# A change to a kernel

A Trainium2 kernel in raw Bass. Each change is traced through the code before it is run; then its result is given, and at the end why.

## The inputs

From the reference program:

~~~python
kernel_name = 'mk_adj_resnorm_d2_adj_r2_3f2e95'
~~~

The reference program's inputs, by name, type and shape:

~~~text
x: float32 [64, 128, 384]
adj: float32 [64, 128, 128]
L0_gnn_Wl: float32 [2, 384, 384]
L0_gnn_bl: float32 [2, 384]
L0_gnn_Ws: float32 [2, 384, 384]
L0_gnn_bs: float32 [2, 384]
L0_gnn_Wr: float32 [2, 384, 384]
L0_gnn_br: float32 [2, 384]
L0_gnn_ln_w: float32 [2, 384]
L0_gnn_ln_b: float32 [2, 384]
L1_gnn_wq: float32 [384, 384]
L1_gnn_bq: float32 [384]
L1_gnn_wk: float32 [384, 384]
L1_gnn_bk: float32 [384]
L1_gnn_wv: float32 [384, 384]
L1_gnn_bv: float32 [384]
L1_gnn_wo: float32 [384, 384]
L1_gnn_bo: float32 [384]
L1_gnn_w1: float32 [384, 1536]
L1_gnn_b1: float32 [1536]
L1_gnn_w2: float32 [1536, 384]
L1_gnn_b2: float32 [384]
L1_gnn_alpha1: float32 [384]
L1_gnn_gamma1: float32 [384]
L1_gnn_alpha2: float32 [384]
L1_gnn_gamma2: float32 [384]
~~~

## The kernel

This version passes the check below. Parts that the changes do not touch are left out, as marked.

~~~python
from contextlib import ExitStack
import concourse.bass as bass
from concourse import mybir
ALU = mybir.AluOpType
ACT = mybir.ActivationFunctionType
# ... lines 6 to 12 stand in the diff
    LN_EPS_OUT = 1e-5
    ATTN_EPS = 1e-10
    TEMPER_INV = float(D) ** -0.5
    RING = 4
    L, R, SELF = 0, 1, 2
    GAIN, SHIFT = 3, 4
    with ExitStack() as ctx:
        def sb(name, shape, dt=F32):
            return ctx.enter_context(nc.sbuf_tensor(name, shape, dt))
        def sem(name):
            return ctx.enter_context(nc.semaphore(name))
        masks = sb("a_masks", [128, 2, 128])
        w_raw = [sb(f"a_w_raw{m}", [128, KC * D]) for m in range(3)]
# ... lines 26 to 32 stand in the diff
        hT_lo = [sb(f"a_hT_lo{l}", [128, KC, 128], F32R) for l in range(N_LAYER)]
        neg_max = sb("a_neg_max", [128, 1])
        exp_bias = sb("a_exp_bias", [128, 1])
        expo = sb("a_expo", [128, S])
        z_sum = sb("a_z_sum", [128, 1])
        e_adj = sb("a_e_adj", [128, S])
# ... lines 39 to 41 left out
        attn = sb("a_attn", [128, 2, S])
        diag_scr = sb("a_diag_scr", [128, S])
# ... lines 44 to 61 left out
        mv2 = sb("a_mv2", [128, 2])
        var_eps2 = sb("a_var_eps2", [128, 1])
# ... lines 64 to 70 stand in the diff
        p_aT = bank("a_p_aT")
        p_T = bank("a_p_T")
        p_hl, p_hs, p_hr = bank("a_p_hl"), bank("a_p_hs"), bank("a_p_hr")
        p_ctx = [bank("a_p_ctx0"), bank("a_p_ctx1")]
        s_const = sem("s_const")
# ... lines 76 to 82 stand in the diff
        s_t_hi = sem("s_t_hi")
        s_t_lo = sem("s_t_lo")
# ... lines 85 to 114 left out
        s_y = sem("s_y")
# ... lines 116 to 119 left out
        s_centred2 = sem("s_centred2")
        s_rstd2 = sem("s_rstd2")
# ... lines 122 to 128 stand in the diff
            return i * (2 * RING) + (2 * off - 1 + layer)
        def wait(eng, s, value):
            if not isinstance(value, int) or value > 0:
                eng.wait_ge(s, value)
        def steps(eng, half):
# ... lines 134 to 137 left out
            with eng.Fori(0, n_batch // RING - 2) as i:
# ... lines 139 to 147 left out
        def three_passes(eng, out, a, b, start, stop):
            a_hi, a_lo = a
            b_hi, b_lo = b
            eng.matmul(out, a_hi, b_hi, start=start, stop=False)
            eng.matmul(out, a_hi, b_lo, start=False, stop=False)
            return eng.matmul(out, a_lo, b_hi, start=False, stop=stop)
        def flat(ap):
            return ap.rearrange("p a b -> p (a b)")
# ... lines 156 to 160 left out
        def piece(j):
            m, k = divmod(j, KC)
            hi, lo = (part[:, k, :] for part in w_split[m])
            raw = w_raw[m % 3][:, k * D:(k + 1) * D]
            if m < 2:
                DH = D // H
# ... lines 167 to 172 stand in the diff
            eng.tensor_tensor(lo, raw, hi.bitcast(F32), ALU.subtract).then_inc(s_alo[j % 2], 1)
        with nc.Block() as block:
            @block.sync
            def _(sp):
                sp.dma_start(x_in[0][:, :], x[0]).then_inc(s_in[0], 16)
                sp.dma_start(w_raw[L][:, :], w_gcn[0, L]).then_inc(s_wload[L], 16)
                sp.dma_start(adj_in[0][:, :], adj[0]).then_inc(s_in[0], 16)
                sp.dma_start(w_raw[R][:, :], w_gcn[0, R]).then_inc(s_wload[R], 16)
                sp.dma_start(rows[0][:, :, :], rows_gcn[0]).then_inc(s_rows[0], 16)
                sp.dma_start(w_raw[SELF][:, :], w_gcn[0, SELF]).then_inc(s_wload[SELF], 16)
                for t in range(1, RING):
# ... lines 184 to 194 stand in the diff
                    sp.dma_start(x1[t], x1_out[slot % 2][:, :]).then_inc(s_free[slot % 2], 16)
                with sp.Fori(0, n_batch // RING - 1) as i:
                    for slot in range(RING):
                        done = i * RING + slot
                        sp.wait_ge(s_y, done + 1)
                        sp.dma_start(x_in[slot][:, :], x[done + RING]).then_inc(s_in[slot], 16)
                        sp.dma_start(adj_in[slot][:, :], adj[done + RING]).then_inc(s_in[slot], 16)
                        store(done, i, slot)
                sp.wait_ge(s_alo[0], 2)
                sp.wait_ge(s_alo[1], 1)
# ... lines 205 to 212 stand in the diff
                pool.wait_ge(s_const, 1)
                pool.affine_select(out=masks[:, 0, :], in_=masks[:, 0, :], compare_op=ALU.is_gt, fill=0.0,
# ... lines 215 to 217 left out
                for s in range(2):
                    pool.memset(x1_out[s][:, :], 0.0).then_inc(s_free[s], 16)
                for parts in w_split[0:2]:
                    for part in parts:
                        pool.memset(part[:, :, :].bitcast(F32), 0.0).then_inc(s_const, 1)
                def norm_scale(q):
                    wait(pool, s_normed, q - 1)
                    pool.wait_ge(s_var, q)
                    pool.tensor_tensor(rstd[:, :], var_eps[:, :], exponent[:, :], ALU.pow).then_inc(s_rstd, 1)
# ... lines 227 to 229 left out
                def norm_shift(q, src, i, off):
                    if src == 0:
                        pool.wait_ge(s_t, q + 1)
                    else:
                        wait(pool, s_y, i * RING + (off - 2))
# ... lines 235 to 237 left out
                def residual_scale(n):
                    wait(pool, s_x1, n - 1)
                    pool.wait_ge(s_var2, n)
                    pool.tensor_tensor(rstd2[:, :], var_eps2[:, :], exponent[:, :], ALU.pow).then_inc(s_rstd2, 1)
                def transposed_lo(n, layer_to):
                    pool.wait_ge(s_t_hi, n + 1)
                    wait(pool, s_p_hs, buffers_free(n))
                    pool.tensor_tensor(flat(hT_lo[layer_to][:, :, :]), flat(hT[layer_to][:, :, :]),
                                       flat(hT_hi[layer_to][:, :, :].bitcast(F32)), ALU.subtract).then_inc(s_t_lo, 1)
                def half(i, off, layer):
                    q = half_no(i, off, layer)
                    static = isinstance(i, int)
                    t = RING * i + off if static else None
                    first = static and t == 0
                    last = static and t == n_batch
                    src = 0 if static and q == 1 else 1 if last else 1 - layer
                    no_next = static and layer == 1 and t == n_batch - 1
                    if last:
                        transposed_lo(q, 1)
                    if last or (layer == 0 and not (static and t < 3)):
                        residual_scale(i * RING + (off - 2))
                    if not first:
# ... lines 260 to 262 left out
                    pool.tensor_tensor(hl_lo[:, :], hl[:, :], hl_hi[:, :].bitcast(F32), ALU.subtract).then_inc(s_hl_lo, 1)
                    late = static and q == 1
                    if first:
                        transposed_lo(1, 0)
                    elif not (last or no_next or late):
                        transposed_lo(q + 1, 1 - layer)
# ... lines 269 to 278 stand in the diff
                    for j in pieces_of(i, off, layer):
                        if j % 2 == 0:
                            low_piece(pool, j)
                    if late:
                        transposed_lo(2, 1)
                transposed_lo(0, 0)
# ... lines 285 to 293 stand in the diff
            def _(act):
                def transposed(n, layer_to, relu):
                    act.wait_ge(s_t, n + 1)
                    wait(act, s_p_hs, buffers_free(n))
                    act.activation(flat(hT[layer_to][:, :, :]), p_T[:, 0:D],
# ... lines 299 to 306 stand in the diff
                    q = half_no(i, off, layer)
                    static = isinstance(i, int)
                    t = RING * i + off if static else None
                    first = static and t == 0
                    last = static and t == n_batch
                    no_next = static and layer == 1 and t == n_batch - 1
                    if last:
                        transposed(q, 1, True)
                    late = static and q == 1
                    act.wait_ge(s_bias_exp, q + 1)
                    wait(act, s_attn, q)
# ... lines 318 to 323 stand in the diff
                    act.wait_ge(s_hl, q + 1)
                    wait(act, s_ctx, q)
                    act.activation(hl_hi[:, :], hl[:, :], ACT.Copy).then_inc(s_hl_hi, 1)
                    act.wait_ge(s_aT, q + 1)
                    act.activation(flat(aT_hi[:, :, :]), p_aT[:, 0:2 * S], ACT.Copy).then_inc(s_aT_hi, 1)
# ... lines 329 to 335 stand in the diff
                        transposed(2, 1, True)
                    if last or (layer == 0 and not (static and t < 3)):
                        write_x1(i, off - 3)
                    for j in pieces_of(i, off, layer):
                        act.wait_ge(s_wload[j // KC % 3], 16 * (N_LAYER + 1 + j // (3 * KC)))
# ... lines 341 to 343 left out
                def norm_apply(q):
                    act.wait_ge(s_mean, q)
                    wait(act, s_scaled, q - 1)
                    act.activation(normed[:, :], ctx_s[:, :], ACT.Identity, bias=neg_mean[:, 0:1]).then_inc(s_centred, 1)
                    act.wait_ge(s_rstd, q)
                    act.wait_ge(s_centred, q)
                    act.activation(normed[:, :], normed[:, :], ACT.Copy, scale=rstd[:, 0:1]).then_inc(s_normed, 1)
                def write_x1(i, off):
# ... lines 352 to 354 left out
                    act.wait_ge(s_free[slot], i * (16 * RING // 2) + 16 * (off // 2 + 1))
                    act.activation(x1_out[slot][:, :], y_res[:, :], ACT.Identity, bias=neg_mean2[:, 0:1]).then_inc(s_centred2, 1)
                    act.wait_ge(s_rstd2, n)
# ... lines 358 to 367 stand in the diff
                def scores_max(q):
                    dve.wait_ge(s_u, q + 1)
                    wait(dve, s_exp, q)
                    dve.tensor_reduce(neg_max[:, :], p_u[:, 0:S], AX.X, ALU.max, negate=True).then_inc(s_max, 1)
# ... lines 372 to 390 left out
                def residual(n, slot):
                    wait(dve, s_centred2, n - 1)
                    dve.wait_ge(s_o, n)
                    dve.scalar_tensor_tensor(out=y_res[:, :], in0=o_nat[:, :], scalar=0.0, in1=x_in[slot][:, :],
                                             op0=ALU.max, op1=ALU.add).then_inc(s_y, 1)
                def residual_stats(n):
                    dve.wait_ge(s_y, n)
# ... lines 398 to 410 left out
                def half(i, off, layer):
                    q = half_no(i, off, layer)
                    static = isinstance(i, int)
                    t = RING * i + off if static else None
                    first = static and t == 0
                    last = static and t == n_batch
                    no_next = static and layer == 1 and t == n_batch - 1
                    slot = (off - layer) % RING
                    if first:
                        dve.wait_ge(s_rows[0], 16)
                    elif static and q == 2:
                        dve.wait_ge(s_rows[1], 16)
                    outer = last or (layer == 0 and not (static and t < 3))
                    if first:
# ... lines 425 to 430 left out
                    dve.scalar_tensor_tensor(out=e_adj[:, :], in0=expo[:, :], scalar=1.0, in1=adj_in[slot][:, :],
# ... lines 432 to 434 left out
                    if not first:
                        context_sum(q, 0 if last else layer)
# ... lines 437 to 441 left out
                    if not first:
# ... lines 443 to 445 left out
                    if not first:
# ... lines 447 to 449 left out
                    dve.scalar_tensor_tensor(out=attn[:, :, :], in0=e_adj[:, :].unsqueeze(1).broadcast_to([128, 2, S]),
                                             scalar=r_den[:, 0:1], in1=masks[:, :, :],
                                             op0=ALU.mult, op1=ALU.mult).then_inc(s_attn, 1)
                    with_bias(q, layer, L, p_hl, s_p_hl, hl, s_hl_lo, s_hl)
                    if not first:
                        norm_mean(q)
                    wait(dve, s_diag, q)
                    dve.scalar_tensor_tensor(out=diag_scr[:, :], in0=e_adj[:, :], scalar=r_den[:, 0:1], in1=ident[:, :],
                                             op0=ALU.mult, op1=ALU.mult, accum_out=diag[:, 0:1]).then_inc(s_diag, 1)
# ... lines 459 to 464 stand in the diff
                    dve.wait_ge(s_hr_hi, q + 1)
                    wait(dve, s_ctx, q)
                    dve.tensor_tensor(hr_lo[:, :], hr[:, :], hr_hi[:, :].bitcast(F32), ALU.subtract).then_inc(s_hr_lo, 1)
                    if layer == 1 and not last and not (static and t < 2):
                        residual(i * RING + (off - 1), (off - 2) % RING)
                    with_bias(q, layer, SELF, p_hs, s_p_hs, hs, s_ctx_s, s_hs)
# ... lines 471 to 482 stand in the diff
                    dve.wait_ge(s_stats2, n)
# ... lines 484 to 496 stand in the diff
            def _(pe):
                def transposes(n, src):
                    wait(pe, s_t_full, n)
                    for k in range(KC):
                        mm = pe.transpose(p_T[:, k * 128:(k + 1) * 128], src[:, k * 128:(k + 1) * 128], ident[:, :])
                    mm.then_inc(s_t, 1)
                def scores(q, layer):
                    pe.wait_ge(s_t_full, q + 1)
                    wait(pe, s_exp, q)
                    for k in range(KC):
                        mm = pe.matmul(p_u[:, 0:S], hT[layer][:, k, :], hT[layer][:, k, :], start=(k == 0), stop=(k == KC - 1))
                    mm.then_inc(s_u, 1)
                pe.wait_ge(s_in[0], 32)
                transposes(0, x_in[0])
                scores(0, 0)
                def half(i, off, layer):
                    q = half_no(i, off, layer)
                    static = isinstance(i, int)
                    t = RING * i + off if static else None
                    first = static and t == 0
                    last = static and t == n_batch
                    no_next = static and layer == 1 and t == n_batch - 1
# ... lines 519 to 525 stand in the diff
                        return mm
                    if last:
# ... lines 528 to 530 left out
                    def next_transposes():
                        if first:
                            pe.wait_ge(s_in[1], 32)
                            transposes(1, x_in[1])
                        elif last or no_next:
# ... lines 536 to 539 left out
                        else:
                            nxt = off + 1
                            pe.wait_ge(s_in[nxt % RING], i * 32 + 32 * (nxt // RING + 1))
                            transposes(q + 1, x_in[nxt % RING])
                    pe.wait_ge(s_t_lo, q + 1)
                    wait(pe, s_hl, q)
                    project(p_hl, L).then_inc(s_p_hl, 1)
                    late = static and q == 1
# ... lines 548 to 550 left out
                    project(p_hr, R).then_inc(s_p_hr, 1)
                    pe.wait_ge(s_attn, q + 1)
                    wait(pe, s_aT_lo, q)
                    for a in range(2):
                        mm = pe.transpose(p_aT[:, a * 128:(a + 1) * 128], attn[:, a, :], ident[:, :])
                    mm.then_inc(s_aT, 1)
                    wait(pe, s_hs, q)
                    project(p_hs, SELF).then_inc(s_p_hs, 1)
                    if late:
                        next_transposes()
                    if first:
                        scores(1, 0)
                    elif not (last or no_next):
# ... lines 564 to 568 left out
                    three_passes(pe, p_ctx[par][:, 0:D], (aT_hi[:, 0, :], aT_lo[:, 0, :]), (hl_hi[:, :], hl_lo[:, :]),
                                 True, False)
# ... lines 571 to 577 stand in the diff
    NCH = H * HP // 128
    GB = 4
    NT = GB * S
    RMS_EPS = 1e-6
    SCALE = float(DH) ** -0.5
    XR = 4
    PERIOD = 2 * GB
    with ExitStack() as ctx:
        def sb(name, shape, dt=F32):
            return ctx.enter_context(nc.sbuf_tensor(name, shape, dt))
        def sem(name):
            return ctx.enter_context(nc.semaphore(name))
        (wq_hi, wq_lo), (wk_hi, wk_lo), (wv_hi, wv_lo), (wo_hi, wo_lo) = w_split
        w1_hi, w1_lo = w1_split
# ... lines 592 to 598 stand in the diff
        xT_hi = [sb(f"b_xT_hi{p}", [128, KC, NT], F32R) for p in range(2)]
        xT_lo = [sb(f"b_xT_lo{p}", [128, KC, NT], F32R) for p in range(2)]
        q_sb, k_sb = ([sb(f"b_{a}{p}", [128, NT]) for p in range(2)] for a in "qk")
        v_sb = [sb(f"b_v{p}", [128, GB, D]) for p in range(2)]
        prob = [sb(f"b_prob{p}", [128, 2, GB, S]) for p in range(2)]
# ... lines 604 to 606 left out
        pT_sb = sb("b_pT_sb", [128, 2 * GB, S])
# ... lines 608 to 617 left out
        p_q = ctx.enter_context(nc.psum_tensor("b_p_q", [128, NT], F32))
        p_k = ctx.enter_context(nc.psum_tensor("b_p_k", [128, NT], F32))
        p_s = ctx.enter_context(nc.psum_tensor("b_p_s", [128, 2, GB, S], F32))
        p_pT = ctx.enter_context(nc.psum_tensor("b_p_pT", [128, 2 * GB, S], F32))
        p_c = ctx.enter_context(nc.psum_tensor("b_p_c", [128, 512], F32))
        p_m = ctx.enter_context(nc.psum_tensor("b_p_m", [128, 512], F32))
        s_const = sem("b_s_const")
# ... lines 625 to 631 stand in the diff
        s_q, s_q_sb = sem("b_s_q"), sem("b_s_q_sb")
        s_k, s_k_sb = sem("b_s_k"), sem("b_s_k_sb")
# ... lines 634 to 645 left out
        s_y, s_sq, s_ms, s_rms = sem("b_s_y"), sem("b_s_sq"), sem("b_s_ms"), sem("b_s_rms")
        s_z, s_x2 = sem("b_s_z"), sem("b_s_x2")
        s_store = [sem(f"b_s_store{s}") for s in range(2)]
        class Item:
            def __init__(self, i, off):
                self.i, self.off = i, off
                self.static = isinstance(i, int)
                self.no = i * PERIOD + off
                self.exists = not self.static or 0 <= self.no < n_batch
# ... lines 655 to 657 left out
            def plus(self, d):
                return Item(self.i, self.off + d)
            def over(self, m):
                return self.i * (PERIOD // m) + self.off // m
        def wait(eng, s, value):
            if not isinstance(value, int) or value > 0:
                eng.wait_ge(s, value)
        def flat(ap):
            return ap.rearrange("p a b -> p (a b)")
        def t_bank(j):
            if j.static and j.no < 5:
                return (p_c, flat(p_pT[:, 0:GB, :]), flat(p_pT[:, GB:2 * GB, :]), flat(p_s[:, 0, :, :]), p_c)[j.no]
            return p_m
        LEAD, TAIL = 5, 7
        def steps(eng, step):
            for n in range(-LEAD, PERIOD):
                step(Item(0, n))
            with eng.Fori(1, n_batch // PERIOD - 1) as i:
# ... lines 676 to 679 left out
        def three_passes(eng, out, a, b, start, stop):
            a_hi, a_lo = a
            b_hi, b_lo = b
            eng.matmul(out, a_hi, b_hi, start=start, stop=False)
            eng.matmul(out, a_hi, b_lo, start=False, stop=False)
            return eng.matmul(out, a_lo, b_hi, start=False, stop=stop)
        COLS = w1.shape[2] // NT
        N_PIECE = KC * COLS
        def w1_piece(j):
            k, c = divmod(j, COLS)
            c = slice(c * NT, (c + 1) * NT)
            return w1[k][:, c], w1_hi[:, k, c], w1_lo[:, k, c]
        def piece_at(n):
            j = n.no - (n_batch - PERIOD) if n.static else -1
            return j if 0 <= j < N_PIECE else None
# ... lines 695 to 716 stand in the diff
                    if j.exists:
                        wait(sp, s_xbo, j.no - 1)
                        sp.dma_start(x_res[j.odd][:, :], x1[j.no]).then_inc(s_xr[j.odd], 16)
                    j = n.plus(-7)
                    if j.exists:
# ... lines 722 to 729 stand in the diff
                steps(sp, step)
                for s in range(2):
                    sp.wait_ge(s_store[s], 16 * (n_batch // 2))
            @block.gpsimd
            def _(pool):
                pool.memset(b_qk[:, :, :], 0.0).then_inc(s_const, 1)
                pool.wait_ge(s_small, 16 * 5)
                def step(n):
                    j = n.plus(-5)
                    if j.exists:
                        pool.wait_ge(s_xr[j.odd], j.over(2) * 16 + 16)
                        wait(pool, s_y, j.no - 1)
                        pool.tensor_tensor(x_bo[j.odd][:, :], x_res[j.odd][:, :], rows[:, 0, :],
                                           ALU.add).then_inc(s_xbo, 1)
                    j = n.plus(-6)
                    if j.exists:
                        pool.wait_ge(s_ms, j.no + 1)
                        pool.tensor_tensor(r_rms[:, :], mean_sq[:, :], exponent[:, :], ALU.pow).then_inc(s_rms, 1)
                        pool.wait_ge(s_z, j.no + 1)
                        wait(pool, s_store[j.odd], j.over(2) * 16)
                        pool.tensor_tensor(x2_out[j.odd][:, :], z[:, :], rows[:, 2, :], ALU.add).then_inc(s_x2, 1)
# ... lines 751 to 757 stand in the diff
                        wait(act, s_rsum, n.no - 1)
                    for b in range(GB):
# ... lines 760 to 763 left out
                def step(n):
                    j = n.plus(5)
                    if j.exists:
                        act.wait_ge(s_t, j.no + 1)
                        act.activation(xT_hi[j.par][:, :, j.sub * S:(j.sub + 1) * S],
                                       t_bank(j)[:, 0:D].rearrange("p (k n) -> p k n", k=KC), ACT.Copy).then_inc(s_t_hi, 1)
                    j = n.plus(-1)
                    if j.exists:
                        act.wait_ge(s_pT, j.no + 1)
                        act.activation(flat(pT_sb[:, :, :]), flat(p_pT[:, :, :]), ACT.Copy).then_inc(s_pT_sb, 1)
                    if n.exists:
                        exps(n, 0)
                    j = n.plus(-5)
                    if j.exists:
                        act.wait_ge(s_cT, j.no + 1)
# ... lines 779 to 784 stand in the diff
                    if n.exists:
                        exps(n, 1).then_inc(s_exp, 1)
                    j = n.plus(1)
                    if j.exists:
# ... lines 789 to 791 left out
                    j = n.plus(-5)
                    if j.exists:
                        act.wait_ge(s_y, j.no + 1)
# ... lines 795 to 797 left out
                    j = piece_at(n)
                    if j is not None:
                        act.wait_ge(s_wload[j % 2], 16 * (j // 2 + 1))
                        act.activation(w1_piece(j)[1], w1_raw[j % 2][:, :], ACT.Copy).then_inc(s_whi, 1)
# ... lines 802 to 811 stand in the diff
                        dve.wait_ge(s_adj[n.par], n.over(PERIOD) * (16 * GB) + 16 * GB)
                        wait(dve, s_pT, n.no - 1)
                        for h in range(2):
                            dve.wait_ge(s_sc, n.no * 2 + (h + 1))
                            dve.scalar_tensor_tensor(out=flat(prob[n.odd][:, h, :, :]), in0=flat(p_s[:, h, :, :]), scalar=SCALE,
                                                     in1=flat(adj_in[n.par][:, :, :]), op0=ALU.mult, op1=ALU.add)\
# ... lines 818 to 821 left out
                    j = n.plus(5)
                    if j.exists:
                        dve.wait_ge(s_t_hi, j.no + 1)
                        c = slice(j.sub * S, (j.sub + 1) * S)
                        dve.tensor_tensor(xT_lo[j.par][:, :, c], t_bank(j)[:, 0:D].rearrange("p (k n) -> p k n", k=KC),
                                          xT_hi[j.par][:, :, c].bitcast(F32), ALU.subtract).then_inc(s_t_lo, 1)
                    j = n.plus(-1)
                    if j.exists:
                        dve.wait_ge(s_exp, j.no + 1)
                        dve.reciprocal(flat(r_sum[j.odd][:, :, :]), flat(row_sum[j.odd][:, :, :])).then_inc(s_rsum, 1)
                    j = n.plus(-2)
                    if j.exists:
# ... lines 834 to 841 left out
                    j = n.plus(-5)
                    if j.exists:
                        dve.wait_ge(s_cT_hi, j.no + 1)
                        dve.tensor_tensor(cT_lo[:, :], p_m[:, 0:D], cT_hi[:, :].bitcast(F32), ALU.subtract).then_inc(s_cT_lo, 1)
                    j = n.plus(-6)
                    if j.exists:
# ... lines 848 to 854 left out
                    j = n.plus(-5)
                    if j.exists:
                        dve.wait_ge(s_xbo, j.no + 1)
                        dve.wait_ge(s_o, j.no + 1)
                        dve.tensor_tensor(y[j.odd][:, :], p_m[:, 0:D], x_bo[j.odd][:, :], ALU.add).then_inc(s_y, 1)
                    j = piece_at(n.plus(-1))
                    if j is not None:
                        dve.wait_ge(s_whi, j + 1)
                        _, hi, lo = w1_piece(j)
                        dve.tensor_tensor(lo, w1_raw[j % 2][:, :], hi.bitcast(F32), ALU.subtract).then_inc(s_wlo, 1)
                steps(dve, step)
            @block.tensor
            def _(pe):
# ... lines 868 to 873 left out
                def step(n):
                    if n.exists:
# ... lines 876 to 878 left out
                        for h in range(2):
                            r = slice(h * HP, h * HP + DH)
                            for b in range(GB):
                                c = slice(b * S, (b + 1) * S)
# ... lines 883 to 886 left out
                    j = n.plus(5)
                    if j.exists:
                        if j.static and j.no < 5:
                            wait(pe, s_t_lo, 1 if j.no == 4 else 0)
                        else:
                            pe.wait_ge(s_v_sb, n.plus(2).no + 1)
                        pe.wait_ge(s_x[j.off % XR], j.over(XR) * 16 + 16)
                        for k in range(KC):
                            mm = pe.transpose(t_bank(j)[:, k * 128:(k + 1) * 128], x_in[j.off % XR][:, k * 128:(k + 1) * 128],
                                              ident[:, :])
                        mm.then_inc(s_t, 1)
                    j = n.plus(-1)
                    if j.exists:
                        pe.wait_ge(s_exp, j.no + 1)
                        wait(pe, s_pT_sb, j.no)
                        for h in range(2):
                            for b in range(GB):
                                mm = pe.transpose(p_pT[:, h * GB + b, :], prob[j.odd][:, h, b, :], ident[:, :])
# ... lines 905 to 911 left out
                    if j.exists:
                        pe.wait_ge(s_cn, j.no - j.sub + GB)
                        if n.plus(5).exists:
                            pe.wait_ge(s_t_lo, n.plus(5).no + 1)
                        elif n.plus(2).exists:
                            pe.wait_ge(s_v_sb, n.plus(2).no + 1)
                        wait(pe, s_y, j.no)
# ... lines 919 to 948 left out
                    if j.exists:
                        pe.wait_ge(s_t_lo, j.no + 1)
                        if n.plus(-5).exists:
                            pe.wait_ge(s_y, n.plus(-5).no + 1)
                        elif n.plus(5).static and n.plus(5).no < 5:
                            wait(pe, s_v_sb, j.no)
                        elif n.plus(5).exists:
                            pe.wait_ge(s_t_lo, n.plus(5).no + 1)
# ... lines 957 to 962 left out
def phase_feed_forward(nc, ident, exponent, x1, x2, w1_split, b1, w2, rows_ff, out, n_batch, S, D, F):
    KC = D // 128
    FC = F // 128
    GB = 4
# ... lines 967 to 971 left out
    with ExitStack() as ctx:
        def sb(name, shape, dt=F32):
            return ctx.enter_context(nc.sbuf_tensor(name, shape, dt))
        def sem(name):
            return ctx.enter_context(nc.semaphore(name))
        w1_hi, w1_lo = w1_split
        w_raw = [sb(f"c_w_raw{k}", [128, D * FC // KC]) for k in range(KC)]
# ... lines 979 to 1001 left out
        def bank(name):
            return ctx.enter_context(nc.psum_tensor(name, [128, 512], F32))
# ... lines 1004 to 1006 left out
        s_small = sem("c_s_small")
        s_wload = [sem(f"c_s_wload{k}") for k in range(KC)]
        s_whi = sem("c_s_whi")
        s_wlo = sem("c_s_wlo")
# ... lines 1011 to 1024 left out
        s_y = sem("c_s_y")
# ... lines 1026 to 1036 left out
        def wait(eng, s, value):
            if not isinstance(value, int) or value > 0:
                eng.wait_ge(s, value)
# ... lines 1040 to 1063 left out
        with nc.Block() as block:
            @block.sync
            def _(sp):
                sp.dma_start(x2_in[0][:, :, :], x2_v[0]).then_inc(s_x2[0], 16)
                sp.dma_start(b1_col[:, :], b1).then_inc(s_small, 16)
                sp.dma_start(rows[:, :, :], rows_ff).then_inc(s_small, 16)
                for k in range(KC):
                    sp.dma_start(w_raw[k][:, :], w2[k]).then_inc(s_wload[k], 16)
                sp.dma_start(x1_in[0][:, :, :], x1_v[0]).then_inc(s_x1[0], 16)
                def group(i, p):
                    if not is_last(i, p):
                        wait(sp, s_y, batches(i, p, 0))
# ... lines 1076 to 1092 left out
            def _(pool):
                for k in range(1, KC):
                    hi, lo = W_PARTS[k]
                    pool.wait_ge(s_whi, k + 1)
                    pool.tensor_tensor(lo, w_raw[k][:, :], hi.bitcast(F32), ALU.subtract).then_inc(s_wlo_pool, 1)
                pool.wait_ge(s_small, 32)
# ... lines 1099 to 1128 left out
            def _(act):
# ... lines 1130 to 1136 left out
                act.wait_ge(s_small, 32)
                def weights_hi(k):
                    act.wait_ge(s_wload[k], 16)
                    act.activation(W_PARTS[k][0], w_raw[k][:, :], ACT.Copy).then_inc(s_whi, 1)
# ... lines 1141 to 1145 left out
                def squares(i, p):
                    for b in range(GB):
                        n = batches(i, p, b)
                        act.wait_ge(s_y, n + 1)
# ... lines 1150 to 1167 left out
            def _(dve):
                def transposed_lo(i, p, b, first=False):
                    dve.wait_ge(s_t_hi, batches(i, p, b) + 1)
                    dve.tensor_tensor(xT_lo[p % 2][:, :, b * S:(b + 1) * S],
                                      t_bank(b, first)[:, 0:D].rearrange("p (k n) -> p k n", k=KC),
                                      xT_hi[p % 2][:, :, b * S:(b + 1) * S].bitcast(F32), ALU.subtract).then_inc(s_t_lo, 1)
# ... lines 1174 to 1176 left out
                dve.wait_ge(s_whi, 1)
                dve.tensor_tensor(lo, w_raw[0][:, :], hi.bitcast(F32), ALU.subtract).then_inc(s_wlo, 1)
                dve.wait_ge(s_small, 32)
                def hidden(n, par):
# ... lines 1181 to 1184 left out
                    dve.tensor_tensor(hid_lo[par][:, :], hid[:, :], hid_hi[par][:, :].bitcast(F32),
                                      ALU.subtract).then_inc(s_hid_lo, 1)
                def sums(i, p):
                    for b in range(GB):
# ... lines 1189 to 1194 left out
                        dve.tensor_tensor(y[b][:, :], p_f2[b][:, 0:D], x2_in[p][:, b, :], ALU.add).then_inc(s_y, 1)
# ... lines 1196 to 1211 left out
                def normalise(n, b, stores):
                    dve.wait_ge(s_rstd, n + 1)
                    wait(dve, s_store[b], stores)
                    dve.tensor_scalar(o_out[b][:, :], z[b][:, :], mv[b][:, 0:1], rstd[b][:, 0:1],
                                      ALU.subtract, ALU.mult).then_inc(s_o, 1)
# ... lines 1217 to 1237 left out
            def _(pe):
                def transposes(i, p, b, first=False):
                    pe.wait_ge(s_x2[p % 2], i * 16 + 16 * (p // 2 + 1))
                    if not first:
                        wait(pe, s_t_lo, batches(i, p, b))
                    for k in range(KC):
                        mm = pe.transpose(t_bank(b, first)[:, k * 128:(k + 1) * 128],
                                          x2_in[p % 2][:, b, k * 128:(k + 1) * 128], ident[:, :])
# ... lines 1246 to 1254 left out
                def out_product(i, p, f):
# ... lines 1256 to 1258 left out
                    if is_first(i, p) and f % (FC // KC) == 0:
                        part = f // (FC // KC)
                        pe.wait_ge(s_wlo if part == 0 else s_wlo_pool, max(part, 1))
                    for b in range(GB):
                        if f == 0:
                            wait(pe, s_y, batches(i, p, b) - (GB - 1))
                        c = slice(b * S, (b + 1) * S)
# ... lines 1266 to 1288 left out
def make_constants(nc, ident, exponent):
    with nc.semaphore("k_s_const") as s_const, nc.Block() as block:
        @block.gpsimd
        def _(pool):
            pool.memset(ident[:, :], 0.0).then_inc(s_const, 1)
            pool.memset(exponent[:, :], -0.5)
            pool.wait_ge(s_const, 1)
            pool.affine_select(out=ident[:, :], in_=ident[:, :], compare_op=ALU.not_equal, fill=1.0,
                               base=0, pattern=[[-1, 128]], channel_multiplier=1)
def graph_stack_kernel(nc, x, adj, w_gcn, rows_gcn, w_attn, bqk, rows_at, w1, b1, w2, rows_ff, out):
    n_batch, S, D = x.shape
    F = b1.shape[0] * b1.shape[1]
    H = 2 * bqk.shape[3]
    KC = D // 128
    HP = 64
    x1 = nc.dram_tensor("x1_scratch", (n_batch, S, D), F32, kind="Internal").ap()
    x2 = nc.dram_tensor("x2_scratch", (n_batch, S, D), F32, kind="Internal").ap()
    with ExitStack() as ctx:
        def parts(name, cols, to):
            return [to.enter_context(nc.sbuf_tensor(f"{name}_{part}", [128, KC, cols], F32R)) for part in ("hi", "lo")]
        ident = ctx.enter_context(nc.sbuf_tensor("k_ident", [128, 128], F32))
# ... lines 1310 to 1319 stand in the diff
    import numpy as _np
    P, D, F, H, L = 128, 384, 1536, 8, 2
    KC, FC = D // P, F // P
# ... lines 1323 to 1327 left out
    w_gcn = w.transpose(0, 1, 3, 2).reshape(L, 3, KC, P, D).transpose(0, 1, 3, 2, 4).reshape(L, 3, P, KC * D)
    rows_gcn = _np.stack([a['L0_gnn_bl'], a['L0_gnn_br'], a['L0_gnn_bs'], a['L0_gnn_ln_w'], a['L0_gnn_ln_b']], 1)
    return {
        'x': a['x'],
        'adj': a['adj'],
        'w_gcn': w_gcn,
        'rows_gcn': _np.broadcast_to(rows_gcn[:, None], (L, P, 5, D)),
        'w_attn': _np.stack([a[f'L1_gnn_w{m}'] for m in 'qkvo']).reshape(4, KC, P, D).transpose(0, 2, 1, 3).reshape(4, P, KC * D),
        'bqk': _np.stack([a['L1_gnn_bq'], a['L1_gnn_bk']]).reshape(2, H // 2, 2, D // H).transpose(0, 2, 3, 1),
        'rows_at': every_partition(a['L1_gnn_bo'], a['L1_gnn_alpha1'], a['L1_gnn_gamma1'], a['L1_gnn_bv']),
        'w1': a['L1_gnn_w1'].reshape(KC, P, F),
# ... lines 1339 to 1360 left out
~~~

## The check

Each version is built for the chip and then run in the instruction-level simulator with its race detector on. The run must end, and the outputs must be finite and agree with the reference within bounds. A version can fail by a data race, a semaphore race, a deadlock, NaN or inf, wrong values, a read of memory that it has not written, or a refusal by the build. The simulator fills memory that was never written with NaN and refuses most reads of bytes that still belong to an earlier tile.

## Change 1, to the kernel above

~~~diff
--- before.py
+++ after.py
@@ -6,7 +6,7 @@
 AX = mybir.AxisListType
 F32 = mybir.dt.float32
 F32R = mybir.dt.float32r
-def phase_graph_conv(nc, ident, exponent, x, adj, w_gcn, rows_gcn, x1, w_attn, w_split, n_batch, S, D, H):
+def phase_graph_conv(nc, ident, exponent, x_ring, x1_out, s_free, s_x1_in, x, adj, w_gcn, rows_gcn, x1, w_attn, w_split, n_batch, S, D, H):
     KC = D // 128
     N_LAYER = 2
     LN_EPS_GCN = 1e-12
@@ -26,7 +26,7 @@
         w_hi = [[sb(f"a_w_hi{l}{m}", [128, KC, D], F32R) for m in range(3)] for l in range(N_LAYER)]
         w_lo = [[sb(f"a_w_lo{l}{m}", [128, KC, D], F32R) for m in range(3)] for l in range(N_LAYER)]
         rows = [sb(f"a_rows{l}", [128, 5, D]) for l in range(N_LAYER)]
-        x_in = [sb(f"a_x_in{s}", [128, D]) for s in range(RING)]
+        x_in = x_ring
         adj_in = [sb(f"a_adj_in{s}", [128, S]) for s in range(RING)]
         hT = [sb(f"a_hT{l}", [128, KC, 128]) for l in range(N_LAYER)]
         hT_hi = [sb(f"a_hT_hi{l}", [128, KC, 128], F32R) for l in range(N_LAYER)]
@@ -64,7 +64,6 @@
         neg_mean2 = sb("a_neg_mean2", [128, 1])
         rstd2 = sb("a_rstd2", [128, 1])
         filler = sb("a_filler", [128, 1])
-        x1_out = [sb(f"a_x1_out{s}", [128, D]) for s in range(2)]
         def bank(name):
             return ctx.enter_context(nc.psum_tensor(name, [128, 512], F32))
         p_u = bank("a_p_u")
@@ -76,7 +75,7 @@
         s_wload = [sem(f"s_wload{m}") for m in range(3)]
         s_rows = [sem(f"s_rows{l}") for l in range(N_LAYER)]
         s_whi = sem("s_whi")
-        s_wlo = [sem(f"s_wlo{l}") for l in range(N_LAYER)]
+        s_wlo = [[sem(f"s_wlo{l}{m}") for m in range(3)] for l in range(N_LAYER)]
         s_in = [sem(f"s_in{s}") for s in range(RING)]
         s_t = sem("s_t")
         s_t_full = sem("s_t_full")
@@ -122,7 +121,6 @@
         s_x1 = sem("s_x1")
         s_ahi = sem("s_ahi")
         s_alo = [sem(f"s_alo{e}") for e in range(2)]
-        s_free = [sem(f"s_x1_free{s}") for s in range(2)]
         def half_no(i, off, layer):
             if isinstance(i, int) and RING * i + off in (0, n_batch):
                 return 0 if i == 0 else 2 * n_batch - 1
@@ -167,6 +165,10 @@
                 hi, lo = (part.rearrange("p (h d) -> p h d", h=H)[:, :, 0:DH] for part in (hi, lo))
                 raw = raw.rearrange("p (h d) -> p h d", h=H)
             return raw, hi, lo
+        def weights_lo(eng, l, m):
+            eng.wait_ge(s_whi, 3 * l + m + 1)
+            eng.tensor_tensor(flat(w_lo[l][m][:, :, :]), w_raw[m][:, :],
+                              flat(w_hi[l][m][:, :, :].bitcast(F32)), ALU.subtract).then_inc(s_wlo[l][m], 1)
         def low_piece(eng, j):
             eng.wait_ge(s_ahi, j + 1)
             raw, hi, lo = piece(j)
@@ -184,11 +186,11 @@
                     sp.dma_start(x_in[t][:, :], x[t]).then_inc(s_in[t], 16)
                     sp.dma_start(adj_in[t][:, :], adj[t]).then_inc(s_in[t], 16)
                 for m in (L, R, SELF):
-                    sp.wait_ge(s_wlo[0], m + 1)
+                    sp.wait_ge(s_wlo[0][m], 1)
                     sp.dma_start(w_raw[m][:, :], w_gcn[1, m]).then_inc(s_wload[m], 16)
                 sp.dma_start(rows[1][:, :, :], rows_gcn[1]).then_inc(s_rows[1], 16)
                 for m in range(3):
-                    sp.wait_ge(s_wlo[1], m + 1)
+                    sp.wait_ge(s_wlo[1][m], 1)
                     sp.dma_start(w_raw[m][:, :], w_attn[m]).then_inc(s_wload[m], 16)
                 def store(t, i, slot):
                     sp.wait_ge(s_x1, t + 1)
@@ -205,8 +207,8 @@
                 sp.dma_start(w_raw[0][:, :], w_attn[3]).then_inc(s_wload[0], 16)
                 for t in range(n_batch - RING, n_batch):
                     store(t, 0, t % RING)
-                for s in range(2):
-                    sp.wait_ge(s_free[s], 16 * (n_batch // 2 + 1))
+                    sp.wait_ge(s_y, t + 1)
+                    sp.dma_start(x_in[t % RING][:, :], x1[t % RING]).then_inc(s_x1_in[t % RING], 16)
             @block.gpsimd
             def _(pool):
                 pool.memset(masks[:, :, :], 1.0).then_inc(s_const, 1)
@@ -269,10 +271,7 @@
                     if not first:
                         norm_gain(q, src)
                     if first:
-                        for m in (L, R, SELF):
-                            pool.wait_ge(s_whi, 3 + m + 1)
-                            pool.tensor_tensor(flat(w_lo[1][m][:, :, :]), w_raw[m][:, :],
-                                               flat(w_hi[1][m][:, :, :].bitcast(F32)), ALU.subtract).then_inc(s_wlo[1], 1)
+                        weights_lo(pool, 1, SELF)
                         pool.wait_ge(s_rows[1], 16)
                     else:
                         norm_shift(q, src, i, off)
@@ -285,9 +284,9 @@
                 pool.wait_ge(s_rows[0], 16)
                 steps(pool, half)
                 n = 2 * n_batch
-                residual_scale(n_batch - 1)
                 norm_scale(n)
                 norm_gain(n, 1)
+                residual_scale(n_batch - 1)
                 norm_shift(n, 1, n_batch // RING, n_batch % RING + 1)
                 residual_scale(n_batch)
             @block.scalar
@@ -299,8 +298,8 @@
                                    ACT.Relu if relu else ACT.Copy).then_inc(s_t_full, 1)
                     act.wait_ge(s_t_full, n + 1)
                     act.activation(flat(hT_hi[layer_to][:, :, :]), flat(hT[layer_to][:, :, :]), ACT.Copy).then_inc(s_t_hi, 1)
-                def weights_hi(l):
-                    for m in (L, R, SELF):
+                def weights_hi(l, which):
+                    for m in which:
                         act.wait_ge(s_wload[m], 16 * (l + 1))
                         act.activation(flat(w_hi[l][m][:, :, :]), w_raw[m][:, :], ACT.Copy).then_inc(s_whi, 1)
                 def half(i, off, layer):
@@ -318,6 +317,7 @@
                     act.activation(expo[:, :], p_u[:, 0:S], ACT.Exp, bias=exp_bias[:, 0:1],
                                    scale=TEMPER_INV, accum_out=z_sum[:, 0:1]).then_inc(s_exp, 1)
                     if first:
+                        weights_hi(1, (L, R))
                         transposed(1, 0, False)
                     elif not (last or no_next or late):
                         transposed(q + 1, 1 - layer, layer == 0)
@@ -329,7 +329,7 @@
                     act.wait_ge(s_hr, q + 1)
                     act.activation(hr_hi[:, :], hr[:, :], ACT.Copy).then_inc(s_hr_hi, 1)
                     if first:
-                        weights_hi(1)
+                        weights_hi(1, (SELF,))
                     else:
                         norm_apply(q)
                     if late:
@@ -358,10 +358,10 @@
                     act.wait_ge(s_centred2, n)
                     act.activation(x1_out[slot][:, :], x1_out[slot][:, :], ACT.Copy, scale=rstd2[:, 0:1]).then_inc(s_x1, 1)
                 transposed(0, 0, False)
-                weights_hi(0)
+                weights_hi(0, (L, R, SELF))
                 steps(act, half)
+                norm_apply(2 * n_batch)
                 write_x1(n_batch // RING, n_batch % RING - 2)
-                norm_apply(2 * n_batch)
                 write_x1(n_batch // RING, n_batch % RING - 1)
             @block.vector
             def _(dve):
@@ -459,6 +459,9 @@
                     if not first:
                         norm_var(q)
                     with_bias(q, layer, R, p_hr, s_p_hr, hr, s_hr_lo, s_hr)
+                    if first:
+                        weights_lo(dve, 1, L)
+                        weights_lo(dve, 1, R)
                     dve.wait_ge(s_aT_hi, q + 1)
                     dve.tensor_tensor(flat(aT_lo[:, :, :]), p_aT[:, 0:2 * S], flat(aT_hi[:, :, :].bitcast(F32)),
                                       ALU.subtract).then_inc(s_aT_lo, 1)
@@ -471,12 +474,8 @@
                     for j in pieces_of(i, off, layer):
                         if j % 2 == 1:
                             low_piece(dve, j)
-                    if last:
-                        residual(n_batch - 1, (n_batch - 2) % RING)
                 for m in (L, R, SELF):
-                    dve.wait_ge(s_whi, m + 1)
-                    dve.tensor_tensor(flat(w_lo[0][m][:, :, :]), w_raw[m][:, :],
-                                      flat(w_hi[0][m][:, :, :].bitcast(F32)), ALU.subtract).then_inc(s_wlo[0], 1)
+                    weights_lo(dve, 0, m)
                 steps(dve, half)
                 def outer_statistics(n):
                     residual_stats(n)
@@ -484,13 +483,14 @@
                     dve.memset(filler[:, :], 0.0)
                     residual_mean(n)
                     residual_var(n)
-                outer_statistics(n_batch - 1)
                 context_sum(2 * n_batch, 1)
                 norm_stats(2 * n_batch)
                 dve.wait_ge(s_stats, 2 * n_batch)
                 dve.memset(filler[:, :], 1.0)
                 norm_mean(2 * n_batch)
                 norm_var(2 * n_batch)
+                residual(n_batch - 1, (n_batch - 2) % RING)
+                outer_statistics(n_batch - 1)
                 residual(n_batch, (n_batch - 1) % RING)
                 outer_statistics(n_batch)
             @block.tensor
@@ -519,7 +519,7 @@
                     par = 0 if first else 1 if last else 1 - layer
                     def project(out, m):
                         if static and q in (0, 2):
-                            pe.wait_ge(s_wlo[layer], m + 1)
+                            pe.wait_ge(s_wlo[layer][m], 1)
                         for k in range(KC):
                             mm = three_passes(pe, out[:, 0:D], (hT_hi[layer][:, k, :], hT_lo[layer][:, k, :]),
                                               (w_hi[layer][m][:, k, :], w_lo[layer][m][:, k, :]), k == 0, k == KC - 1)
@@ -571,7 +571,7 @@
                     three_passes(pe, p_ctx[par][:, 0:D], (aT_hi[:, 1, :], aT_lo[:, 1, :]), (hr_hi[:, :], hr_lo[:, :]),
                                  False, True).then_inc(s_ctx, 1)
                 steps(pe, half)
-def phase_attention(nc, ident, exponent, x1, adj, w_split, bqk, rows_at, x2, w1, w1_split, n_batch, S, D, H):
+def phase_attention(nc, ident, exponent, x_ring, s_x1_in, x1_stores, x1, adj, w_split, bqk, rows_at, x2, w1, w1_split, n_batch, S, D, H):
     KC = D // 128
     DH = D // H
     HP = 64
@@ -592,7 +592,7 @@
         b_qk = sb("b_b_qk", [128, 2, NCH])
         rows = sb("b_rows", [128, 4, D])
         w1_raw = [sb(f"b_w1_raw{s}", [128, NT]) for s in range(2)]
-        x_in = [sb(f"b_x_in{s}", [128, D]) for s in range(XR)]
+        x_in = x_ring
         x_res = [sb(f"b_x_res{s}", [128, D]) for s in range(2)]
         x_bo = [sb(f"b_x_bo{s}", [128, D]) for s in range(2)]
         adj_in = [sb(f"b_adj_in{p}", [128, GB, S]) for p in range(2)]
@@ -625,7 +625,7 @@
         s_small = sem("b_s_small")
         s_wload = [sem(f"b_s_wload{s}") for s in range(2)]
         s_whi, s_wlo = sem("b_s_whi"), sem("b_s_wlo")
-        s_x = [sem(f"b_s_xin{s}") for s in range(XR)]
+        s_x = s_x1_in
         s_xr = [sem(f"b_s_xr{s}") for s in range(2)]
         s_adj = [sem(f"b_s_adj{p}") for p in range(2)]
         s_t, s_t_hi, s_t_lo = sem("b_s_t"), sem("b_s_t_hi"), sem("b_s_t_lo")
@@ -695,22 +695,22 @@
         with nc.Block() as block:
             @block.sync
             def _(sp):
-                for s in range(2):
-                    sp.dma_start(x_in[s][:, :], x1[s]).then_inc(s_x[s], 16)
+                for b in range(GB):
+                    sp.dma_start(adj_in[0][:, b, :], adj[b]).then_inc(s_adj[0], 16)
                 sp.wait_ge(s_const, 1)
                 for a in range(2):
                     for h in range(2):
                         sp.dma_start(b_qk[h * HP:h * HP + DH, a, :], bqk[a, h]).then_inc(s_small, 16)
                 sp.dma_start(rows[:, :, :], rows_at).then_inc(s_small, 16)
-                for j in range(2):
-                    sp.dma_start(w1_raw[j][:, :], w1_piece(j)[0]).then_inc(s_wload[j], 16)
+                for s, value in x1_stores:
+                    sp.wait_ge(s, value)
                 def step(n):
                     j = n.plus(7)
-                    if j.exists and not (j.static and j.off < 2):
+                    if j.exists and not (j.static and j.no < XR):
                         wait(sp, s_t, j.no - XR + 1)
                         sp.dma_start(x_in[j.off % XR][:, :], x1[j.no]).then_inc(s_x[j.off % XR], 16)
                     j = n.plus(5)
-                    if j.exists:
+                    if j.exists and not (j.static and j.no < GB):
                         wait(sp, s_logit, j.no * 2 - 2 * (GB + j.sub))
                         sp.dma_start(adj_in[j.par][:, j.sub, :], adj[j.no]).then_inc(s_adj[j.par], 16)
                     j = n.plus(-4)
@@ -722,8 +722,9 @@
                         sp.wait_ge(s_x2, j.no + 1)
                         sp.dma_start(x2[j.no], x2_out[j.odd][:, :]).then_inc(s_store[j.odd], 16)
                     j = piece_at(n.plus(1))
-                    if j is not None and j >= 2:
-                        sp.wait_ge(s_wlo, j - 1)
+                    if j is not None:
+                        if j >= 2:
+                            sp.wait_ge(s_wlo, j - 1)
                         sp.dma_start(w1_raw[j % 2][:, :], w1_piece(j)[0]).then_inc(s_wload[j % 2], 16)
                 for m in range(-7, -LEAD):
                     step(Item(0, m))
@@ -751,7 +752,6 @@
                 steps(pool, step)
             @block.scalar
             def _(act):
-                act.wait_ge(s_small, 16 * 5)
                 def exps(n, h):
                     act.wait_ge(s_max, n.no * 2 + (h + 1))
                     if h == 0:
@@ -779,6 +779,8 @@
                         act.activation(cT_hi[:, :], p_m[:, 0:D], ACT.Copy).then_inc(s_cT_hi, 1)
                     j = n.plus(1)
                     if j.exists:
+                        if j.static and j.no == 0:
+                            act.wait_ge(s_small, 16 * 5)
                         act.wait_ge(s_q, j.no + 1)
                         act.activation(q_sb[j.odd][:, :], p_q[:, :], ACT.Identity,
                                        bias=b_qk[:, 0, j.sub:j.sub + 1]).then_inc(s_q_sb, 1)
@@ -802,10 +804,11 @@
                 steps(act, step)
             @block.vector
             def _(dve):
-                dve.wait_ge(s_small, 16 * 5)
                 def step(n):
                     j = n.plus(2)
                     if j.exists:
+                        if j.static and j.no == 0:
+                            dve.wait_ge(s_small, 16 * 5)
                         dve.wait_ge(s_v, j.no + 1)
                         dve.tensor_tensor(v_sb[j.par][:, j.sub, :], p_m[:, 0:D], rows[:, 3, :], ALU.add).then_inc(s_v_sb, 1)
                     if n.exists:
@@ -1310,10 +1313,17 @@
         exponent = ctx.enter_context(nc.sbuf_tensor("k_exponent", [128, 1], F32))
         w1_split = parts("k_w1", F, ctx)
         make_constants(nc, ident, exponent)
+        RING = 4
         with ExitStack() as attn:
             w_split = [parts(f"k_w{m}", cols, attn) for m, cols in (("q", H * HP), ("k", H * HP), ("v", D), ("o", D))]
-            phase_graph_conv(nc, ident, exponent, x, adj, w_gcn, rows_gcn, x1, w_attn, w_split, n_batch, S, D, H)
-            phase_attention(nc, ident, exponent, x1, adj, w_split, bqk, rows_at, x2, w1, w1_split, n_batch, S, D, H)
+            x_ring = [attn.enter_context(nc.sbuf_tensor(f"k_x_ring{s}", [128, D], F32)) for s in range(RING)]
+            x1_out = [attn.enter_context(nc.sbuf_tensor(f"k_x1_out{s}", [128, D], F32)) for s in range(2)]
+            s_x1_in = [attn.enter_context(nc.semaphore(f"s_x1_in{s}")) for s in range(RING)]
+            s_free = [attn.enter_context(nc.semaphore(f"s_x1_free{s}")) for s in range(2)]
+            phase_graph_conv(nc, ident, exponent, x_ring, x1_out, s_free, s_x1_in, x, adj, w_gcn, rows_gcn, x1,
+                             w_attn, w_split, n_batch, S, D, H)
+            x1_stores = [(s, 16 * (n_batch // 2 + 1)) for s in s_free]
+            phase_attention(nc, ident, exponent, x_ring, s_x1_in, x1_stores, x1, adj, w_split, bqk, rows_at, x2, w1, w1_split, n_batch, S, D, H)
         phase_feed_forward(nc, ident, exponent, x1, x2, w1_split, b1, w2, rows_ff, out, n_batch, S, D, F)
 _OUTS = [((64, 128, 384), 'float32')]
 def _laid_out(t):
~~~

### Trace

1. Hunks in order.
- Phase A signature: takes `x_ring`, `x1_out`, `s_free`, `s_x1_in`; `x_in`, `x1_out` and `s_free` are no longer allocated there.
- `s_wlo` becomes one semaphore per layer and matrix; helper `weights_lo(eng, l, m)`.
- SP: weight reloads wait `s_wlo[l][m] >= 1`. The tail adds four loads of `x1[0..3]` into the ring and drops the `s_free` waits.
- Pool, first half: layer 1 low parts only for SELF. Pool tail: `residual_scale(n_batch - 1)` moves behind `norm_gain(n, 1)`.
- ACT: `weights_hi(l, which)`, with L and R of layer 1 moved earlier; the tail runs `norm_apply(128)` first.
- DVE: low parts of L and R in the first half; `residual(63)` and `outer_statistics(63)` move behind `norm_var(128)`.
- PE: `project` waits on `s_wlo[layer][m]`.
- Phase B: ring and `s_x` come from outside; `adj[0..3]` load at the start; `w1_raw` loads for pieces 0 and 1 leave the prologue; SP waits on `x1_stores`; the step guards for x, adj and pieces change; the ACT and DVE waits on `s_small` move into item 0.
- Caller: allocates the ring, `x1_out` and six semaphores in the scope `attn`.

2. Layer 1 weights. Does ACT, waiting in the first half for `s_wload[L] >= 32`, close a cycle? SP issues that load after `s_wlo[0][L] >= 1`. DVE raises it before `steps`, after `s_whi >= 1`, and ACT's `weights_hi(0, (L, R, SELF))` comes before `steps` too. No part of that chain needs the first half. `s_whi` then runs 4 (L), 5 (R), 6 (SELF), and `weights_lo` waits `3 * l + m + 1` = 4, 5, 6. SELF's high part follows `s_hr`, which DVE raises before its own `weights_lo(dve, 1, L)`. The chain advances.

3. Reuse of `w_raw[m]`. Third loads wait `s_wlo[1][m] >= 1`, with m=0 and 1 written by DVE and m=2 by Pool. Each low part follows its high part through `s_whi`, so both readers are finished. PE at q=2 is on layer 1 and waits on its own matrix's semaphore. Splitting the semaphores keeps two engines off one count.

4. Ring loads at the end of phase A. For t=60: `store(60)` waits `s_x1 >= 61`, then `s_y >= 61`, then x_in[0] is loaded from x1[0]. Has x1[0] landed? Each `write_x1` waits on `s_free[slot]` for the store two batches back, so `s_x1 >= 61` implies stores up to 59 have landed. The old occupant of x_in[0] is read last by residual 61, covered by `s_y >= 61`; the steady loop frees slots by the same count. The last trip, t=63, needs `s_y >= 64`, which residual 64 gives.

5. Stores 62 and 63 may still be in flight at the end of the block. Their source `x1_out` now lives in the outer scope, and phase B's SP waits `s_free[s] >= 16 * 33` = 528: one Pool memset increment of 16 plus 32 stores of 16. It does so before reading x1[4] or issuing any `x_res` load. This closes.

6. Tail of phase A. DVE: norm_mean(128), norm_var(128), residual(63) (needs `s_o >= 63`, `s_centred2 >= 62`), statistics 63, then residual(64). ACT: norm_apply(128), write_x1 for 63. Pool: scale and gain for 128, residual_scale(63) on `s_var2 >= 63`, then norm_shift(128) on `s_y >= 63`. Each wait is met by something earlier on the other queues; no cycle shows.
Formerly residual(63), through `s_o >= 63`, also ordered norm 127 before `context_sum(128)` and `norm_var(128)` overwrote `ctx_s` and `var_eps`. ACT's `hr_hi` in half 127 precedes norm_apply(127), so `s_ctx` does not supply that order for `ctx_s`. The bodies of `context_sum`, `norm_mean` and `norm_var` (lines 372 to 390) are left out, so a race here can be neither shown nor excluded.

7. Phase B ring. Item j in 0..3 is skipped by `j.no < XR`; each `s_x[j]` holds 16 from phase A, and PE waits `over(4) * 16 + 16` = 16. Item 4 loads after `s_t >= 1` and brings `s_x[0]` to 32, which PE expects. adj: four prologue loads give `s_adj[0]` = 64, the DVE's wait for items 0 to 3, and `j.no < GB` skips exactly those.

8. Moved waits on `s_small`. The printed ACT read of `b_qk` is the q evacuation, with the wait placed before it at item 0. DVE's first printed use of `rows` is the v addition at item 0, also behind the wait. Both are reached in static steps, at n=-1 and n=-2. Five small loads give 80. Good.

9. w1 pieces. The prologue loads for pieces 0 and 1 are gone. Does the step now issue both? SP uses `piece_at(n.plus(1))`, and `piece_at` gives `n.no - (n_batch - PERIOD) if n.static else -1`. With n_batch=64 and PERIOD=8, piece 0 needs n.plus(1).no = 56, so n.no = 55. Static head steps run from -5 to 7. The loop is `Fori(1, n_batch // PERIOD - 1)` = Fori(1, 7). Phase A's `Fori(0, n_batch // RING - 1)` reads `x[done + RING]`, which stays inside 64 batches only if the end is exclusive, so i is 1..6 and the loop covers n=8..55.

10. Step 55 is therefore the loop's i=6, off=7, with i a register. `n.plus(1)` is `Item(i, 8)`, `isinstance(i, int)` is false, and `piece_at` returns None. Could the tail cover it? Lines 676 to 679 are left out, but items 8..55 belong to the loop, and the tail must continue at 56 for each item to be stepped once. At 56, `piece_at(57)` gives j=1. No printed line issues the load of piece 0. The old code was whole because pieces 0 and 1 came from the prologue, and j=2 is met at n=57, a static step.

11. Consequence, followed through the queues. ACT at n=56 has `piece_at(n)` = 0 and waits `s_wload[0] >= 16`. Only even pieces increment that semaphore. Piece 1's load goes to `s_wload[1]`. Piece 2's load is next for `s_wload[0]`, at SP's n=57, behind `sp.wait_ge(s_wlo, 1)`. `s_wlo` becomes 1 when DVE finishes piece 0, behind `dve.wait_ge(s_whi, 1)`, and `s_whi` comes from the very ACT instruction that waits. ACT waits for SP, SP for DVE, DVE for ACT. The missing load cannot turn into a read of stale bytes, because the wait stands before the read.

12. Weighing. The cycle over piece 0 follows from printed lines and holds on every schedule. The unseen waits in the phase A tail leave an earlier race possible but unproved. The ring, the store counts and the weight split close. The forecast is that phase B stops near item 56 with ACT, SP and DVE waiting on one another.

Verdict before the run: it deadlocks (chance of passing: 4 in 100).

### Result

The version deadlocked.

~~~text
DeadlockException: Deadlock detected!
simulate(): machine quiescent with 11 timeline(s) still parked — deadlock:
  Core 0: DVE waits for ACT, ACT waits for SP, SP waits for DVE.
  The program has branches, so an instruction said to be still to come may never run.
  Core 0: DVE is stuck at I-5834 (TensorTensor, kernel.py:829): b_s_t_hi (Sem184) is 62 and must be >= 63. ACT I-5067 (Activation, kernel.py:768) would add 1, but comes 1 instruction after I-5065, where ACT is stuck; 1 more instruction would add to it.
  Core 0: ACT is stuck at I-5065 (Activation, kernel.py:803): b_s_wload0 (Sem175) is 0 and must be >= 16. SP I-4266 (DMACopy, kernel.py:728) would add 16, but SP is stuck at it; 3 more instructions would add to it.
  Core 0: SP is stuck at I-4266 (DMACopy, kernel.py:728): b_s_wlo (Sem178) is 0 and must be >= 1. DVE I-5852 (TensorTensor, kernel.py:867) would add 1, but comes 11 instructions after I-5834, where DVE is stuck; 8 more instructions would add to it.
  Core 0: PE is stuck at I-7634 (EventSemaphore, jus
~~~

## Trying a fix

Steps 9 to 11 found it: `b_s_wload0` stands at 0 under ACT's wait for 16 because piece 0's load was never issued, and SP's wait for `b_s_wlo` >= 1 closes the cycle through DVE. The repair supplies that load in SP's first static tail step, where `j` is 1.

~~~diff
--- before.py
+++ after.py
@@ -723,4 +723,6 @@
                         sp.dma_start(x2[j.no], x2_out[j.odd][:, :]).then_inc(s_store[j.odd], 16)
                     j = piece_at(n.plus(1))
+                    if j == 1:
+                        sp.dma_start(w1_raw[0][:, :], w1_piece(0)[0]).then_inc(s_wload[0], 16)
                     if j is not None:
                         if j >= 2:
~~~

Piece 0 now loads at item 56, before piece 1 and before SP reaches the wait for piece 2. It brings `s_wload[0]` to 16, the count ACT needs, and piece 2 later brings it to 32. SP's printed waits at item 56 need only work of earlier items, so no new cycle shows. Space is unchanged. The remaining risk is a hidden race in the reordered tail of the first phase or behind the stop; a pass is likely. Chance of passing: 88 in 100.

The patched version passed the check.

The pass confirms that piece 0 now loads in time; the patched version was not run on a chip. The patch cures the fault and keeps these loads out of the prologue. That the tail starts at 56, with `j` equal to 1, rested on left-out lines; the pass bears it out. The forecast's "only work of earlier items" should say earlier steps: at step 56 `s_t` must reach 60, which is item 59's transpose, issued in step 54.

## Why change 1 failed

A look-ahead load exists only where the index function yields its piece in the step that looks ahead. The rule is in the code: `piece_at` returns None for every dynamic item. Before the change the prologue loaded pieces 0 and 1, so the first look-ahead load was piece 2, from a static step. A chip would hang as well (not run): the Trainium skill's page "Debugging Trainium Hangs" names unsatisfiable semaphore waits as a cause.

The trace in hindsight. The forecast was right, by the real cause: steps 9 to 11 found the missing load and the three-engine cycle. Step 4 is false where it says "stores up to 59 have landed": `s_x1 >= 61` means that batch 60 was written, whose `s_free` wait covers only the even stores up to 58; the odd ones are covered up to 57. The conclusion for x1[0] stands. Step 9 inferred the loop's end from printed lines, and step 10 the tail, whose lines are left out; the message's counts of 62 and 63 bear them out. The order doubt of step 6 rested on left-out lines; the patched version keeps those lines unchanged and passes, so no race showed there in the simulator.

To carry over. When prologue loads move into a software-pipelined step, check for each index that its look-ahead step is one where the index function yields a value, here a static step and not the last trip of the hardware loop. Where it is not, as for piece 0 here, the load needs its own place ahead of any wait that depends on it, as the patch gives it.
